# A change to a kernel

A Trainium2 kernel in raw Bass for eight cores. Each change is traced through the code before it is run; then its result is given, and at the end why.

## The inputs

From the reference program:

~~~python
kernel_name = 'mk_xattn_ffn_d4_seqx_r8_05b3f1'
~~~

The reference program's inputs, by name, type and shape, before any split over the cores:

~~~text
x: float32 [4, 256, 256]
ctx_2048: float32 [4, 256, 256]
itok_BxS_0_1023: int32 [4, 256]
itok_BxS_13_99985: int32 [4, 256]
mask_BxS2_bk0: bool [4, 256]
L0_ffn_w1: float32 [704, 256]
L0_ffn_w2: float32 [256, 704]
L0_ffn_w3: float32 [704, 256]
L1_ffn_router_w: float32 [8, 256]
L1_ffn_w1: float32 [8, 352, 256]
L1_ffn_w2: float32 [8, 256, 176]
L2_xattn_W_kvc: float32 [256, 64]
L2_xattn_W_dq: float32 [256, 96]
L2_xattn_W_uq: float32 [96, 2048]
L2_xattn_W_qr: float32 [96, 1024]
L2_xattn_W_uk: float32 [64, 2048]
L2_xattn_W_kr: float32 [64, 64]
L2_xattn_W_uv: float32 [64, 2048]
L2_xattn_W_o: float32 [2048, 256]
L2_ffn_gate_weight: float32 [32, 256]
L2_ffn_gate_up_proj: float32 [32, 192, 256]
L2_ffn_down_proj: float32 [32, 256, 96]
L3_ffn_Wq: float32 [256, 256]
L3_ffn_Wk: float32 [256, 256]
L3_ffn_Wv: float32 [256, 256]
L3_ffn_Wo: float32 [256, 256]
L3_ffn_w_ln1: float32 [256]
L3_ffn_w_ln2: float32 [256]
L3_ffn_Wr: float32 [8, 256]
L3_ffn_Wg: float32 [8, 512, 256]
L3_ffn_Wu: float32 [8, 512, 256]
L3_ffn_Wd: float32 [8, 256, 512]
~~~

## The kernel

This version passes the check below. Parts that the changes do not touch are left out, as marked.

~~~python
from contextlib import ExitStack
import numpy as np
import concourse.bass as bass
from concourse import mybir
F32 = mybir.dt.float32
BF16 = mybir.dt.bfloat16
F32R = mybir.dt.float32r
I32 = mybir.dt.int32
U8 = mybir.dt.uint8
ALU = mybir.AluOpType
ACT = mybir.ActivationFunctionType
AX = mybir.AxisListType
NCORES = 8
P = 128
B, S, D = 4, 256, 256
T = S
NT = T // P
KD = D // P
# ... lines 19 to 29 left out
SCALE2 = 1.0 / float(np.sqrt(HD2 + R2))
H3, HD3 = 16, 16
HP3 = 32
SCALE3 = 1.0 / float(np.sqrt(HD3))
VOCAB, E_TOK = 12500, 4
PAIRS = H2 // 2
QUADS = NT * H2 // 4
# ... lines 37 to 78 left out
FIRST_FILLS = (("own", 0, 4), ("rope", 0, 7), ("own", 1, 5), ("own", 2, 2), ("own", 3, 3), ("rope", 1, 6))
# ... lines 80 to 94 left out
        self.eng, self.sem, self.n = eng, sem, 0
# ... lines 96 to 100 left out
def build(nc, a, out):
    ctx = ExitStack()
    with ctx:
        def sb(name, shape, dt=F32):
            return ctx.enter_context(nc.sbuf_tensor(name, shape, dt))
        sems = {}
        def sem(name):
            if name not in sems:
                sems[name] = ctx.enter_context(nc.semaphore(name))
            return sems[name]
        def arena(name, size, whole_dt=F32):
            whole = sb(name, [P, size // 4], whole_dt)
            end = [0]
            def piece(shape, dt=whole_dt, at=None):
                n = int(np.prod(shape[1:])) * mybir.dt.size(dt) // 4
# ... lines 116 to 124 left out
        ps = ctx.enter_context(nc.psum_tensor("ps", [P, 8, 512], F32))
# ... lines 126 to 144 left out
        ctxTf = ctxT[:, :, :].rearrange("p k s -> p (k s)")
        ctx_sb = sb("ctx_sb", [P, KD, D])
        big = arena("big", 64 * 1024)
        w1T, w3T = (big([P, KD * F0]) for _ in range(2))
        w2T = big([FC0, NC0 * D])
        w1q, w3q = (big([P, KD, F0], BF16) for _ in range(2))
        w2q = big([FC0, NC0, D], BF16)
        WuqT, WukT, WuvT = big([P, H2, QC]), big([P, H2, KVC]), big([P, H2, KVC])
        Wo2 = big([P, H2, D])
        Wqr = big([QC, H2, R2])
        qs = [[big([P, 2, S], at=0 if j == 0 and p == 0 else None) for p in range(2)] for j in range(4)]
        E = [big([P, 4, S]) for _ in range(4)]
        ET = [big([P, 8, P]) for _ in range(2)]
        oT = [big([P, 8, P]) for _ in range(NT)]
        Wq3, Wk3 = (big([P, KD, H3 * HP3]) for _ in range(2))
        Wv3 = big([P, KD, D])
        Wo3 = big([P, QUADS3, D])
        wln1, wln2 = big([P, D]), big([P, D])
        v3 = big([P, NT, H3, HP3], at=0)
        kept_sg, kept_u = big([P, KEPT, T], at=16 * 1024), big([P, KEPT, T])
        rounded = arena("rounded", 41 * 1024, F32R)
        h_hi, h_lo = ([rounded([P, 2 * T]) for _ in range(2)] for _ in range(2))
        down_hi, down_lo = ([rounded([P, D]) for _ in range(DOWN_SLOTS)] for _ in range(2))
        gate_hi, gate_lo = ([rounded([P, 2 * D]) for _ in range(GATE_SLOTS)] for _ in range(2))
        absolute = rounded([P, NC0 * D], at=0)
        q_hi, q_lo = rounded([P, 4, 2, S], at=0), rounded([P, 4, 2, S])
        small = arena("small", 16 * 1024)
        xq, xqT = small([P, NT, D], BF16), small([P, KD, T], BF16)
        ctxq = small([P, KD, S], BF16)
        ctxqf = ctxq.rearrange("p k s -> p (k s)")
        sg0, h0_first = small([P, 2, F0H]), small([P, 2, F0H])
        hq = [small([P, F0], BF16) for _ in range(NT)]
        hqT = [small([FC0, NC0, P], BF16) for _ in range(NT)]
        E1, ET1 = small([P, NT, S], at=0), small([P, NT, S])
        sg4, h4 = ([small([P, T], at=0 if j == 0 and n == 0 else None) for j in range(2)] for n in range(2))
# ... lines 180 to 186 stand in the diff
        early = len(units)
        units += [raw[:, 2 * j:2 * j + 2, :].rearrange("p r n -> p (r n)") for j in range(RAW // 2)]
        before_attn3 = len(units)
        units += [big([P, UNIT], at=16 * 1024 if j == 0 else None) for j in range(4)]
        gu4_hi = [rounded([P, KD, 512], at=0 if j == 0 else None) for j in range(SPLIT4)]
        gu4_lo = [rounded([P, KD, 512]) for _ in range(SPLIT4)]
        owner = sb("owner", [P, 32], BF16)
        owners1 = sb("owners1", [P, MOES["moe1"]["E"], REST1], BF16)
        cw_parts = sb("cw_parts", [P, NT, P], BF16)
        cwT, cwT3 = sb("cwT", [P, T], BF16), sb("cwT3", [P, T], BF16)
        amc, amx = (sb(n, [P, NT * KD]) for n in ("amc", "amx"))
        ds, qs8 = (sb(n, [P, 2, NT * KD]) for n in ("ds", "qs8"))
        dsx, dsw, qsx, qsw = ds[:, 0, :], ds[:, 1, :], qs8[:, 0, :], qs8[:, 1, :]
        amc_top, amc_diag = sb("amc_top", [4, 1]), sb("amc_diag", [4, 4])
        sxw = sb("sxw", [P, NT, KD, 2])
        wsum, wmean, wscale = (sb(n, [P, 3]) for n in ("wsum", "wmean", "wscale"))
        amr, deq, qsc, gsc, usc = (sb(n, [P, NT]) for n in ("amr", "deq", "qsc", "gsc", "usc"))
        amh, qsh, dqh = (sb(n, [P, NT]) for n in ("amh", "qsh", "dqh"))
        mask_words = sb("mask_words", [P, S // 4], I32)
        mask_all = mask_words[:, :].bitcast(U8)
        maskneg = sb("maskneg", [1, S], BF16)
        valid = sb("valid", [P, 1])
        mx1, es1, rs1 = (sb(n, [P, NT]) for n in ("mx1", "es1", "rs1"))
        logit, left = (sb(n, [P, NT, 48]) for n in ("logit", "left"))
        top, pick = (sb(n, [P, NT, 8]) for n in ("top", "pick"))
        rt = sb("rt", [P, NT])
        prob_ps, rest_ps = (ps[:, 7, at:at + 64].rearrange("p (t e) -> p t e", t=NT) for at in (64, 128))
        renorm_ps, sums_ps, out_ps = (ps[:, 7, at:at + NT * 8].rearrange("p (t e) -> p t e", t=NT) for at in (192, 224, 256))
        going_on = sb("going_on", [P, NT * 8])
        inv_ps = ps[:, 7, 288:288 + NT]
        prob, cw = sb("prob", [P, NT, 32]), sb("cw", [P, NT, 32])
        router1, router2, router4 = sb("router1", [P, KD, 8]), sb("router2", [P, KD, 32]), sb("router4", [P, KD, E4])
        tok, seg = sb("tok", [P, NT], I32), sb("seg", [P, NT], I32)
        tge = sb("tge", [P, E_TOK, NT])
        segf, segl = sb("segf", [P, NT]), sb("segl", [P, NT])
        Wkvc, Wdq, Wkr = sb("Wkvc", [P, KD, KVC]), sb("Wdq", [P, KD, QC]), sb("Wkr", [KVC, R2])
        absorbed = arena("absorbed", 12 * 1024)
        Aq, Aqr = absorbed([QC, H2, P]), absorbed([QC, H2, R2])
        owners2 = absorbed([P, 32, MOES["moe2"]["F"]], BF16, at=0)
        Ak, Akr = sb("Ak", [KVC, P]), sb("Akr", [KVC, P])
        Bo = sb("Bo", [P, H2 // 2, D])
        h0 = (h0_first, Bo[:, H2 // 4:, :].rearrange("p j d -> p (j d)")[:, 0:F0].rearrange("p (a b) -> p a b", a=2))
        ctx_scaled = Bo[:, 0:2, :].rearrange("p j d -> p (j d)")
        h0f = [h.rearrange("p a b -> p (a b)") for h in h0]
        kvT = sb("kvT", [KVC, S])
        kvc = sb("kvc", [P, KD, KVC])
        KT, KT_sin = sb("KT", [P, S]), tmp[:, 0:S]
        KT_hi, KT_lo = sb("KT_hi", [P, S], F32R), sb("KT_lo", [P, S], F32R)
        qcT = sb("qcT", [QC, S])
        qcos, qsin, kidx = (sb(n, [P, S]) for n in ("qcos", "qsin", "kidx"))
        kcos, ksin = xl[:, 0, :], xl[:, 1, :]
        out01 = sb("out01", [P, NT, S], BF16)
        out01t = tmp[:, S:2 * S]
        nmx, esum, ersum = (sb(n, [P, 2, 4]) for n in ("nmx", "esum", "ersum"))
        def quad_scores(i):
            b = 2 * (i % 2)
# ... lines 243 to 249 stand in the diff
            g = w[:, 0:D].rearrange("p (k f) -> p k f", k=KD)
            return (g,) if MOES[name]["same"] else (g, w[:, D:2 * D].rearrange("p (k f) -> p k f", k=KD))
        def gate_width(n):
            return chunk_width(n) - D
        def weights_row(name):
            return cwT3 if name == "moe3" else cwT
        def owners(name, c):
            if name == "moe3":
                return owner[:, c // 2:c // 2 + 1].to_broadcast([P, P])
            if name == "moe1" and c < MOES["moe1"]["E"]:
                return owner[:, c:c + 1].to_broadcast([P, P])
            if name == "moe1":
                return owners1[:, :, :].rearrange("p e f -> p (e f)")[:, (c - MOES["moe1"]["E"]) * P:][:, 0:P]
            return owners2.rearrange("p e f -> p (e f)")[:, c * P:(c + 1) * P]
        def turned_cw(name):
            return bank16(CWT_BANK[name])[:, 2 * T:3 * T]
        def weighed(name, c):
            return ps[:, CB_BANKS[c // 2 % 3], c % 2 * T:(c % 2 + 1) * T]
        def residual(name, t):
            if name in ("attn1", "moe1"):
                return ps[:, 4 * (1 - t), 0:D]
            return ps[:, 7, t * D:(t + 1) * D]
        def cw_part(j, experts, n):
            return cw_parts[:, 0:n, 32 * j:32 * j + experts]
        def unit_parts(u):
            w = units[u % len(units)]
            return (w[:, 0:KD * 512].rearrange("p (k f) -> p k f", k=KD),
                    w[:, KD * 512:UNIT].rearrange("p (j d) -> p j d", j=2))
        block = ctx.enter_context(nc.Block())
        @block.sync
        def _(sp):
            def load(dst, name, sm):
                sp.dma_start(dst, a[name]).then_inc(sem(sm), 16)
            load(x[:, :, :], "x", "x_loaded")
            load(ctxT[:, :, :], "ctxT", "ctxT_loaded")
            load(ident16[:, :], "ident16", "consts_loaded")
            load(ident[:, :], "ident", "consts_loaded")
            load(w1T[:, :], "w1T", "w0_loaded0")
            load(w3T[:, :], "w3T", "w0_loaded1")
            load(w2T[:, :], "w2T", "w0_loaded2")
            sp.dma_start(mask_words[:, :], a["mask"].partition_broadcast(P).rearrange("p o t -> p (o t)")
                         ).then_inc(sem("mask_loaded"), 16)
            load(ctx_sb[:, :, :], "ctx", "ctx_loaded")
            load(tok[:, :], "tok", "tokens_loaded")
            load(seg[:, :], "seg", "tokens_loaded")
            load(WuqT, "WuqT", "query_loaded")
            load(WukT, "WukT", "query_loaded")
            for dst, n in ((WuvT, "WuvT"), (Wqr, "Wqr"), (Wkvc[:, :, :], "Wkvc"),
                           (Wdq[:, :, :], "Wdq"), (Wkr[:, :], "Wkr"), (qcos[:, :], "qcos"), (qsin[:, :], "qsin"),
                           (kcos, "kcos"), (ksin, "ksin"), (kidx[:, :], "kidx"), (Wo2, "Wo2")):
                load(dst, n, "attn2_loaded")
            load(router1[:, :, :], "router1", "routers_loaded")
# ... lines 302 to 308 stand in the diff
                    sp.wait_ge(sem("down_split"), n - RAW + 1)
                sp.dma_start(raw[:, n % RAW, 0:chunk_width(n)], a[f"{name}_w"][c]).then_inc(sem(f"raw{n % RAW}_loaded"), 16)
            for n in range(LOADED_FIRST):
                load_chunk(n)
            sp.wait_ge(sem("Aq_ready"), 2)
            sp.wait_ge(sem("Bo_ready"), 4)
            sp.wait_ge(sem("Aqr_ready"), 1)
            for dst, n in ((Wq3, "Wq3"), (Wk3, "Wk3"), (Wv3, "Wv3"), (Wo3, "Wo3")):
                load(dst, n, "attn3_loaded")
            for dst, n in ((wln1, "wln1"), (wln2, "wln2")):
                sp.dma_start(dst, a[n].partition_broadcast(P).rearrange("p o t -> p (o t)")).then_inc(sem("attn3_loaded"), 16)
            for n in range(LOADED_FIRST, CHUNKS):
                load_chunk(n)
            for u in range(UNITS):
                if u == 0:
                    sp.wait_ge(sem("attn2_y_ready"), QUADS)
                elif u == early:
                    sp.wait_ge(sem("down_split"), CHUNKS)
                elif u == before_attn3:
                    sp.wait_ge(sem("attn_o_done"), QUADS + QUADS3)
                elif u >= len(units):
                    sp.wait_ge(sem("down_done"), CHUNKS + u - len(units) + 1)
                sp.dma_start(units[u % len(units)], a["moe4_w"][u]).then_inc(sem(f"unit{u % len(units)}_loaded"), 16)
            sp.wait_ge(sem("out_ready"), 1)
            sp.dma_start(out, xn[:, 0, :]).then_inc(sem("stored"), 16)
            sp.wait_ge(sem("stored"), 16)
        @block.gpsimd
        def _(pool):
            G = nc.gpsimd
            def inverse_root(name, to=rstd, n=NT):
                pool.wait_ge(sem("var_ready"), NORM[name] + 1)
                G.tensor_tensor(to[:, 0:n], rtmp[:, 0:n], neghalf[:, 0:n], ALU.pow).then_inc(sem("rstd_ready"), 1)
            def low_gate(n):
                width = gate_width(n)
                pool.wait_ge(sem("gate_hi_made"), n + 1)
                G.tensor_tensor(gate_lo[n % GATE_SLOTS][:, 0:width], raw[:, n % RAW, 0:width],
                                gate_hi[n % GATE_SLOTS][:, 0:width].bitcast(F32), ALU.subtract).then_inc(sem("gate_split"), 1)
            def low_down(n):
                pool.wait_ge(sem("down_hi_made"), n + 1)
                G.tensor_tensor(down_lo[n % DOWN_SLOTS], raw[:, n % RAW, gate_width(n):chunk_width(n)],
                                down_hi[n % DOWN_SLOTS].bitcast(F32), ALU.subtract).then_inc(sem("down_split"), 1)
            def first_low(n):
                for k in range(n, n + GATE_SLOTS):
                    low_gate(k)
                low_down(n)
            def low_parts(name, stop):
                m = MOES[name]
                for n in range(m["first"], m["first"] + m["N"]):
# ... lines 357 to 381 left out
            for n, (_, j, _) in enumerate(ACT_FILLS):
                pool.wait_ge(sem("q_own_saved"), n + 1)
                q1 = qs[j][0][KVC:P, :, :]
                G.tensor_tensor(q1, q1, qcos[KVC:P, :].unsqueeze(1).to_broadcast([P - KVC, 2, S]), ALU.mult
# ... lines 386 to 414 left out
        def _(act):
# ... lines 416 to 451 left out
            def absolute_sum(j):
                rows, n = ws[j].shape
# ... lines 454 to 456 left out
                A.activation(absolute[0:rows, 0:n], ws[j], ACT.Abs, accum_out=wsum[0:rows, j:j + 1]).then_inc(sem("wsum_ready"), 1)
            def to_whole(j):
                rows = ws[j].shape[0]
                A.activation(ws[j], ws[j], ACT.Identity, bias=rounding[0:rows, 0:1], scale=wscale[0:rows, j:j + 1]
# ... lines 461 to 499 left out
            for t in range(NT):
                act.wait_ge(sem("Aq_ready"), t + 1)
                some = slice(t * H2 // 2, (t + 1) * H2 // 2)
# ... lines 503 to 552 left out
            def query_hi(g):
                for hp in (2 * g, 2 * g + 1):
                    act.wait_ge(sem("q2_ready"), hp + 1)
                    if hp >= 4:
                        act.wait_ge(sem("attn_s_ready"), NT * (hp - 4) // 2 + NT)
                    A.copy(q_hi[:, hp % 4, :, :], qs[hp % 4][0]).then_inc(sem("q2_hi_ready"), 1)
            def move_turned2(p):
# ... lines 560 to 562 left out
                half = slice(1, 2) if p >= SHARE_FROM else slice(0, 2)
                A.copy(ET[p % 2][:, 4 * half.start:8, :].rearrange("p j t -> p (j t)"),
# ... lines 565 to 574 left out
            for i in range(QUADS + 3):
                if SHARE_FROM <= i - 2 < QUADS:
                    move_turned2(i - 2)
                if i < QUADS:
                    act.wait_ge(sem("attn_max_ready"), i + 1)
                    for h in range(4):
                        score = head_scores(i, h)
# ... lines 582 to 585 left out
                    move_turned2(i - 2)
                p = i - 3
                if 0 <= p < QUADS:
                    g, tt = p // 2, p % 2
                    act.wait_ge(sem("attn_o_done"), p + 1)
                    A.copy(oT[tt][:, 2 * g:2 * g + 2, :].rearrange("p j t -> p (j t)"), ps[:, 6, tt * T:(tt + 1) * T]
                           ).then_inc(sem("attn2_oT_ready"), 1)
                if i in (0, 2, 4):
                    query_hi(i // 2 + 1)
                if QUADS <= i + 1 < QUADS + GATE_SLOTS:
                    if i + 1 == QUADS:
                        act.wait_ge(sem("attn_s_ready"), QUADS)
                    high_gate(MOES["moe2"]["first"] + i + 1 - QUADS)
            m2 = MOES["moe2"]
            high_down(m2["first"])
            act.wait_ge(sem("q_filled"), len(ALL_FILLS))
            A.copy(owners2, owner[:, :].unsqueeze(2).to_broadcast([P, 32, MOES["moe2"]["F"]])).then_inc(sem("owners2_made"), 1)
            save_x("moe2")
            move_xnT("moe2")
            split_xT("moe2")
            route_exp("moe2", 32)
            moe_silu("moe2")
            save_x("moe3")
            split_xT("moe3")
            moe_silu("moe3")
            def high_part4(u):
                act.wait_ge(sem(f"unit{u % len(units)}_loaded"), 16 * (u // len(units) + 1))
                if u >= SPLIT4:
                    act.wait_ge(sem("gu_ready"), CHUNKS + u - SPLIT4 + 1)
                A.copy(gu4_hi[u % SPLIT4], unit_parts(u)[0]).then_inc(sem("gu4_hi_made"), 1)
            act.wait_ge(sem("down_done"), CHUNKS)
            high_part4(0)
            high_part4(1)
            save_x("ln3", 1)
            A.copy(xl[:, 0, :], ps[:, 0, 0:D]).then_inc(sem("xl_saved"), 1)
            move_xnT("attn3")
            def move_keys(i):
                act.wait_ge(sem("attn3_q_moved"), i + 1)
                if i >= 2:
                    act.wait_ge(sem("attn_s_ready"), QUADS + i - 1)
                A.copy(k3[i % 2], ps[:, 6 + i % 2, P:P + S]).then_inc(sem("attn3_k_moved"), 1)
            def move_o3(p):
                act.wait_ge(sem("attn_o_done"), QUADS + p + 1)
                if p >= 2:
                    act.wait_ge(sem("attn3_y_ready"), p - 1)
                A.copy(o3T[p % 2], ps[:, 6, 0:P]).then_inc(sem("attn3_oT_ready"), 1)
            move_keys(0)
            high_part4(2)
            move_keys(1)
            high_part4(3)
            def exp3(i):
                act.wait_ge(sem("attn_max_ready"), QUADS + i + 1)
                for h in range(4):
                    hh = 4 * i + h
                    score = head_scores(i, h)
                    ins = A.activation(score, score, ACT.Exp, bias=nmx[:, i % 2, h:h + 1], scale=-1.0,
                                       accum_out=es3[:, hh:hh + 1])
                ins.then_inc(sem("attn_e_ready"), 1)
            def move_turned3(p):
                act.wait_ge(sem("attn_e_turned"), QUADS + p + 1)
                if p >= 2:
                    act.wait_ge(sem("attn_o_done"), QUADS + p - 1)
                A.copy(ET[p % 2][:, 4:8, :].rearrange("p j t -> p (j t)"), ps[:, 5, :]).then_inc(sem("attn_et_act"), 1)
            exp3(0)
            exp3(1)
            move_keys(2)
            move_keys(3)
            for p in range(QUADS3):
                if p >= 2:
                    move_o3(p - 2)
                if p + 1 == QUADS3 - 1:
                    exp3(p + 1)
                move_turned3(p)
                if 2 <= p + 1 < QUADS3 - 1:
                    exp3(p + 1)
            move_o3(QUADS3 - 2)
            move_o3(QUADS3 - 1)
            act.wait_ge(sem("xn_ready"), XN_ALL["moe4"])
            A.copy(xl[:, 0, :], ps[:, 7, 0:D]).then_inc(sem("xl_saved"), 1)
# ... lines 665 to 682 left out
        def _(pe):
# ... lines 684 to 690 left out
            def idle_products(name):
                bank, n = IDLE[name]
                for _ in range(n):
# ... lines 694 to 933 left out
            for i in range(QUADS + 4):
                if i < QUADS:
# ... lines 936 to 940 left out
                    for h in range(4):
                        o = head_scores(i, h)
# ... lines 943 to 947 left out
                    ins.then_inc(sem("attn_s_ready"), 1)
# ... lines 949 to 951 left out
                if 0 <= p < QUADS:
# ... lines 953 to 959 left out
                    for h in range(4):
                        for c in range(KD):
                            j = (h % 2) * KD + c
                            ins = pe.transpose(ps[:, 4 + h // 2, j * P:(j + 1) * P], E[p % 4][:, h, c * P:(c + 1) * P],
                                               ident[:, :])
                    ins.then_inc(sem("attn_e_turned"), 1)
                p = i - 3
                if 0 <= p < QUADS:
                    tt = p % 2
                    pe.wait_ge(sem("attn_et_act"), p + 1)
                    if p >= SHARE_FROM:
                        pe.wait_ge(sem("attn2_et_dve"), p - SHARE_FROM + 1)
                    if p >= 1:
                        pe.wait_ge(sem("attn2_oT_ready"), p)
                    turned = ET[tt].rearrange("p (h c) t -> p h c t", c=KD)
                    for e in range(2):
                        o = ps[e * KVC:(e + 1) * KVC, 6, tt * T:(tt + 1) * T].rearrange("p (j t) -> p j t", t=P)
                        for c in range(KD):
                            ins = pe.matmul(o, kvc[:, c, :], turned[:, e::2, c, :], start=(c == 0), stop=(c == KD - 1))
                    ins.then_inc(sem("attn_o_done"), 1)
                if i == Y_FROM:
                    pe.wait_ge(sem("q_fill_read"), len(DVE_FILLS))
                    residual_first(x, NT)
                for p in range(i - 3) if i == Y_FROM else range(i - 4, i - 3):
                    if i >= Y_FROM and p < QUADS:
                        tt = p % 2
                        pe.wait_ge(sem("attn2_oT_ready"), p + 1)
                        for k in (p // 2 * 2, p // 2 * 2 + 1):
                            ins = pe.matmul(ps[:, 7, tt * D:(tt + 1) * D], oT[tt][:, k, :], Bo[:, k, :], start=False,
                                            stop=False, skip_group_check=True)
                        ins.then_inc(sem("attn2_y_ready"), 1)
            idle_products("moe2")
            turn_xn("moe2")
            router("moe2", router2, 32)
            moe_matmuls("moe2")
            idle_products("moe3")
            turn_xn("moe3")
            moe_matmuls("moe3")
            pe.wait_ge(sem("attn3_loaded"), 16 * 6)
            idle_products("attn3")
            turn_xn("attn3")
            wait_xnT("attn3")
            pe.wait_ge(sem("x_saved"), SAVED["ln3"] + 1)
            def queries_keys(i):
                if i >= 2:
                    pe.wait_ge(sem("attn3_k_moved"), i - 1)
                rows = slice(i * P, (i + 1) * P)
                bank = 6 + i % 2
                for o, w, tokens in ((ps[:, bank, 0:P], Wq3, P), (ps[:, bank, P:P + S], Wk3, S)):
                    for k in range(KD):
                        ins = pe.matmul(o, w[:, k, rows], xnT[:, k, 0:tokens], start=(k == 0), stop=(k == KD - 1))
                ins.then_inc(sem("attn3_qk_ready"), 1)
            queries_keys(0)
            queries_keys(1)
            pe.wait_ge(sem("xl_saved"), 1)
            def scores3(i):
                if i >= 2:
                    pe.wait_ge(sem("attn3_p_ready"), i - 1)
# ... lines 1018 to 1026 stand in the diff
                        ins = pe.matmul(ps[:, 4, t * D:(t + 1) * D], xnT[:, k, t * P:(t + 1) * P], Wv3[:, k, :],
                                        start=(k == 0), stop=(k == KD - 1))
                ins.then_inc(sem("attn3_v_ready"), 1)
            def turn_probs3(p):
                pe.wait_ge(sem("attn3_p_ready"), p + 1)
                if p == 0:
                    pe.wait_ge(sem("attn3_v_moved"), 1)
                else:
                    pe.wait_ge(sem("attn_et_act"), QUADS + p)
                    pe.wait_ge(sem("attn3_et_dve"), p)
                for h in range(4):
                    for c in range(KD):
                        j = (h % 2) * KD + c
                        ins = pe.transpose(ps[:, 4 + h // 2, j * P:(j + 1) * P], E[p % 4][:, h, c * P:(c + 1) * P], ident[:, :])
                ins.then_inc(sem("attn_e_turned"), 1)
            def outputs3(p):
                pe.wait_ge(sem("attn_et_act"), QUADS + p + 1)
                pe.wait_ge(sem("attn3_et_dve"), p + 1)
                if p == 0:
                    pe.wait_ge(sem("attn3_k_moved"), QUADS3)
                    residual_first(xl, 1)
                else:
                    pe.wait_ge(sem("attn3_oT_ready"), p)
                for h in range(4):
                    for c in range(KD):
                        ins = pe.matmul(ps[h * HP3:(h + 1) * HP3, 6, 0:P], v3[:, c, 4 * p + h, :], ET[p % 2][:, h * KD + c, :],
                                        start=(c == 0), stop=(c == KD - 1))
                ins.then_inc(sem("attn_o_done"), 1)
            def project3(p):
                pe.wait_ge(sem("attn3_oT_ready"), p + 1)
                pe.matmul(ps[:, 7, 0:D], o3T[p % 2], Wo3[:, p, :], start=False, stop=False, skip_group_check=True
                          ).then_inc(sem("attn3_y_ready"), 1)
            scores3(0)
            scores3(1)
            values3()
            queries_keys(2)
            queries_keys(3)
            for i in range(2, QUADS3 + 2):
                turn_probs3(i - 2)
                if i < QUADS3:
                    scores3(i)
                    outputs3(i - 2)
                if 3 <= i <= QUADS3:
                    project3(i - 3)
            for p in range(QUADS3 - 2, QUADS3):
                outputs3(p)
                project3(p)
            idle_products("moe4")
            turn_xn("moe4", 1)
            router("moe4", router4, E4, 1)
            def gate_up4(u):
                if u >= SLOT_BANKS4:
                    pe.wait_ge(sem("h4_made"), u - SLOT_BANKS4 + 1)
                pe.wait_ge(sem("gu4_split"), u + 1)
                passes = [(v, w, k) for v, w in ((x_hi, gu4_hi), (x_lo, gu4_hi), (x_hi, gu4_lo)) for k in range(KD)]
                for i, (v, w, k) in enumerate(passes):
                    ins = pe.matmul(ps[:, u % SLOT_BANKS4, :], v[:, k, 0:P], w[u % SPLIT4][:, k, :], start=(i == 0),
                                    stop=(i == len(passes) - 1))
                ins.then_inc(sem("gu_ready"), 1)
            def turn_h4(u):
                pe.wait_ge(sem("h4_made"), u + 1)
                if u >= 2:
                    pe.wait_ge(sem("moe4_hT_ready"), u - 1)
                for j in range(2):
                    ins = pe.transpose(ps[:, 3 + u % 2, j * P:(j + 1) * P], h4[u % 2][:, j * P:(j + 1) * P], ident[:, :])
                ins.then_inc(sem("moe4_h_turned"), 1)
            def down4(u):
                _, d = unit_parts(u)
# ... lines 1095 to 1113 left out
        def _(dve):
            ch = Chain(dve, sem("dve_steps"))
            V = nc.vector
            def norm_stats(name, src, square=False, tiles=range(NT)):
# ... lines 1118 to 1123 left out
                some = slice(tiles.start, tiles.stop)
# ... lines 1125 to 1150 left out
            def split_xT(name, tiles=NT):
                some = slice(0, tiles * P)
# ... lines 1153 to 1160 left out
            def round_fp8(dst, v, scratch):
# ... lines 1162 to 1167 left out
                return V.tensor_tensor(dst, v, scratch, ALU.subtract)
            def groups(v):
                return v.rearrange("p (g n) -> p g n", n=P)
            def spread(v):
                return v.unsqueeze(2).to_broadcast([P, NT * KD, P])
# ... lines 1173 to 1203 left out
            ch.do(V.tensor_tensor(sxw[:, :, :, :], dsx.rearrange("p (t k) -> p t k", k=KD).unsqueeze(3).to_broadcast([P, NT, KD, 2]),
                                  dsw.rearrange("p (k n) -> p k n", k=KD).unsqueeze(1).to_broadcast([P, NT, KD, 2]), ALU.mult))
# ... lines 1206 to 1246 left out
            V.tensor_copy(owners1[:, :, :], owner[:, 0:MOES["moe1"]["E"]].unsqueeze(2).to_broadcast([P, MOES["moe1"]["E"], REST1])
# ... lines 1248 to 1259 left out
            for t in range(NT):
                b = 4 * (1 - t)
                one = slice(t, t + 1)
# ... lines 1263 to 1333 left out
            def normed_cw(name, E_, miss, n):
# ... lines 1335 to 1341 left out
                spread_rt = inv_ps[:, 0:n].unsqueeze(2).to_broadcast([P, n, E_])
# ... lines 1343 to 1358 left out
            def route_top2(name, n=NT):
# ... lines 1360 to 1370 left out
                V.tensor_tensor(prob[:, 0:n, 0:E_], lg, top[:, 0:n, 0:1].to_broadcast([P, n, E_]), ALU.subtract
# ... lines 1372 to 1376 left out
            def route_threshold(name):
# ... lines 1378 to 1385 left out
                V.tensor_tensor(prob[:, :, :], lg, rt[:, :].unsqueeze(2).to_broadcast([P, NT, E_]), ALU.subtract
# ... lines 1387 to 1393 left out
                spread_rt = inv_ps.unsqueeze(2).to_broadcast([P, NT, E_])
# ... lines 1395 to 1404 left out
                ch.do(V.tensor_tensor(renorm_ps, top[:, :, :], inv_ps.unsqueeze(2).to_broadcast([P, NT, 8]), ALU.mult))
# ... lines 1406 to 1415 left out
            def moe_hidden(name):
                m = MOES[name]
                for i in range(pairs(name)):
                    n, some = PAIRED[name] + i, min(2, m["N"] - 2 * i)
                    prod = ps[:, CB_BANKS[i % 3], 0:some * T]
                    kept = slice(2 * i % KEPT, 2 * i % KEPT + some)
# ... lines 1422 to 1454 left out
            def masked(i, left_out, scale):
                for h in range(4):
                    score = head_scores(i, h)
# ... lines 1458 to 1463 left out
            def read_rope(j, bank, hps):
                for hp in hps:
                    if hp >= 4:
                        dve.wait_ge(sem("q2_ready"), hp - 3)
                    for h in range(2):
                        rows = slice(h * R2, (h + 1) * R2)
                        ins = V.tensor_tensor(qs[hp % 4][1][KVC:P, h, :], ps[rows, bank, hp % 2 * S:(hp % 2 + 1) * S],
                                              qsin[rows, :], ALU.mult)
# ... lines 1472 to 1475 left out
            def read_fill2(f):
                kind, j, bank = f
                dve.wait_ge(sem("q_filled"), ALL_FILLS.index(f) + 1)
                if kind == "own":
                    if j >= 4:
                        dve.wait_ge(sem("q2_split"), j - 3)
                    ins = V.tensor_tensor(qs[j % 4][0], ps[:, bank, :].rearrange("p (h s) -> p h s", s=S),
                                          qcos[:, :].unsqueeze(1).to_broadcast([P, 2, S]), ALU.mult)
# ... lines 1484 to 1493 left out
            own0, rope0, own1, _, _, rope1 = FIRST_FILLS
# ... lines 1495 to 1508 left out
            for i in range(QUADS + 2):
                if i < QUADS:
                    dve.wait_ge(sem("attn_s_ready"), i + 1)
                    masked(i, out01[:, i % 2, :], SCALE2)
                p = i - 1
                if 0 <= p < QUADS:
                    dve.wait_ge(sem("attn_e_ready"), p + 1)
                    ch.do(V.reciprocal(ersum[:, p % 2, :], esum[:, p % 2, :]))
                    ch.sync()
                    if p >= 4:
                        dve.wait_ge(sem("attn_e_turned"), p - 3)
                    V.tensor_tensor(E[p % 4], quad_scores(p), ersum[:, p % 2, :].unsqueeze(2).to_broadcast([P, 4, S]), ALU.mult
                                    ).then_inc(sem("attn2_p_ready"), 1)
                for f in FILLS.get(i, ()):
                    read_fill2(f)
                p = i - 2
                if SHARE_FROM <= p < QUADS:
                    dve.wait_ge(sem("attn_e_turned"), p + 1)
                    dve.wait_ge(sem("attn_o_done"), p - 1)
                    V.tensor_copy(ET[p % 2][:, 0:4, :].rearrange("p j t -> p (j t)"), ps[:, 4, :]).then_inc(sem("attn2_et_dve"), 1)
            dve.wait_ge(sem("attn2_y_ready"), QUADS)
            layernorm("moe2")
            move_xnT("moe2")
            split_xT("moe2")
            route_threshold("moe2")
            moe_hidden("moe2")
            layernorm("moe3")
            split_xT("moe3")
            moe_hidden("moe3")
            def after_moe3(t):
                return residual("ln3", t)
            norm_stats("ln3", after_moe3)
            dve.wait_ge(sem("rstd_ready"), NORM["ln3"] + 1)
            ch.do(V.tensor_tensor(rtmp[:, :], rstd[:, :], rstd[:, :], ALU.mult))
            ch.sync()
            ch.do(V.tensor_tensor(rtmp[:, :], rtmp[:, :], mv[:, :, 1], ALU.mult))
            ch.sync()
            V.tensor_scalar(rtmp[:, :], rtmp[:, :], LN_EPS, None, ALU.add).then_inc(sem("var_ready"), 1)
            for t in range(NT):
                ch.do(V.tensor_scalar(ps[:, t, 0:D], after_moe3(t), mv[:, t, 0:1], rstd[:, t:t + 1], ALU.subtract, ALU.mult))
            ch.sync()
            dve.wait_ge(sem("attn3_loaded"), 16 * 6)
            normed("attn3", lambda t: V.scalar_tensor_tensor(xn[:, t, :], ps[:, t, 0:D], rstd2[:, t:t + 1], wln1,
                                                             ALU.mult, ALU.mult))
            move_xnT("attn3")
            def move_queries(i):
# ... lines 1555 to 1563 stand in the diff
            move_queries(0)
            def row_max3(i):
                dve.wait_ge(sem("attn_s_ready"), QUADS + i + 1)
                masked(i, causal01[:, :], SCALE3)
            def probs3(p):
                heads = slice(4 * p, 4 * p + 4)
                dve.wait_ge(sem("attn_e_ready"), QUADS + p + 1)
                ch.do(V.reciprocal(rs3[:, heads], es3[:, heads]))
                ch.sync()
                V.tensor_tensor(E[p % 4], quad_scores(p), rs3[:, heads].unsqueeze(2).to_broadcast([P, 4, S]), ALU.mult
                                ).then_inc(sem("attn3_p_ready"), 1)
            def move_turned3(p):
                dve.wait_ge(sem("attn_e_turned"), QUADS + p + 1)
                if p >= 2:
                    dve.wait_ge(sem("attn_o_done"), QUADS + p - 1)
                V.tensor_copy(ET[p % 2][:, 0:4, :].rearrange("p j t -> p (j t)"), ps[:, 4, :]).then_inc(sem("attn3_et_dve"), 1)
            move_queries(1)
            row_max3(0)
            row_max3(1)
            dve.wait_ge(sem("attn3_v_ready"), 1)
            V.tensor_copy(v3[:, :, :, 0:HD3], ps[:, 4, :].rearrange("p (t h d) -> p t h d", t=NT, d=HD3)
                          ).then_inc(sem("attn3_v_moved"), 1)
            for p in range(QUADS3):
                if p + 1 == QUADS3 - 1:
                    row_max3(p + 1)
                probs3(p)
                if p == 0:
                    move_queries(2)
                    move_queries(3)
                elif p + 1 < QUADS3 - 1:
                    row_max3(p + 1)
                if p < QUADS3 - 2:
                    move_turned3(p)
            move_turned3(QUADS3 - 2)
            move_turned3(QUADS3 - 1)
            dve.wait_ge(sem("attn3_y_ready"), QUADS3)
# ... lines 1600 to 1623 left out
def _shared(i):
    c = np.ascontiguousarray
    def inner(w):
        w = np.swapaxes(w, -1, -2)
        s = w.shape
        return c(np.swapaxes(w.reshape(*s[:-2], s[-2] // P, P, s[-1]), -3, -2))
    def chunks(g, u, d):
        side = [inner(w.reshape(-1, P, D)).reshape(-1, P, D) for w in (g, u) if w is not None]
        return c(np.concatenate(side + [np.swapaxes(d, 1, 2).reshape(-1, P, D)], 2))
    def unit_chunks(g, u, d):
        side = [inner(w.reshape(UNITS, 2 * P, D)) for w in (g, u)]
        gu = np.concatenate(side, 3).reshape(UNITS, P, -1)
        down = np.swapaxes(d, 1, 2).reshape(UNITS, 2, P, D).transpose(0, 2, 1, 3).reshape(UNITS, P, -1)
        return c(np.concatenate([gu, down], 2))
    def heads(w, h):
        return c(w.reshape(w.shape[0], h, -1).transpose(2, 1, 0))
    def padded(w):
        some = np.zeros((*w.shape[:-1], H3, HP3), w.dtype)
        some[..., :HD3] = w.reshape(*w.shape[:-1], H3, HD3)
        return c(some.reshape(*w.shape[:-1], -1))
    def rows1(w):
        return w.reshape(-1, D)[ORDER1]
    ctx, w1 = i["ctx_2048"], i["L1_ffn_w1"]
    return {
        "w1T": inner(i["L0_ffn_w1"]).reshape(P, -1), "w3T": inner(i["L0_ffn_w3"]).reshape(P, -1),
        "w2T": c(i["L0_ffn_w2"].T.reshape(NC0, FC0, D).transpose(1, 0, 2)).reshape(FC0, -1),
        "router1": inner(i["L1_ffn_router_w"]), "router2": inner(i["L2_ffn_gate_weight"]), "router4": inner(i["L3_ffn_Wr"]),
        "moe1_w": chunks(rows1(w1[:, :w1.shape[1] // 2]), rows1(w1[:, w1.shape[1] // 2:]),
                         np.swapaxes(rows1(np.swapaxes(i["L1_ffn_w2"], 1, 2)).reshape(1, -1, D), 1, 2)),
        "moe2_w": chunks(i["L2_ffn_gate_up_proj"][:, :96], i["L2_ffn_gate_up_proj"][:, 96:], i["L2_ffn_down_proj"]),
        "moe3_w": chunks(ctx, None, ctx), "moe4_w": unit_chunks(i["L3_ffn_Wg"], i["L3_ffn_Wu"], i["L3_ffn_Wd"]),
        "Wkvc": inner(i["L2_xattn_W_kvc"].T), "Wdq": inner(i["L2_xattn_W_dq"].T),
        "WuqT": heads(i["L2_xattn_W_uq"], H2), "WukT": heads(i["L2_xattn_W_uk"], H2), "WuvT": heads(i["L2_xattn_W_uv"], H2),
        "Wqr": i["L2_xattn_W_qr"].reshape(QC, H2, R2), "Wkr": i["L2_xattn_W_kr"],
        "Wo2": c(i["L2_xattn_W_o"].reshape(H2, HD2, D).transpose(1, 0, 2)),
# ... lines 1659 to 1665 stand in the diff
def _rotation(positions):
    half = R2 // 2
    inv_freq = 1.0 / 10000.0 ** (np.arange(half, dtype=np.float32) / half)
    ang = (positions.astype(np.float32)[None, :] * inv_freq[:, None]).astype(np.float32)
    cos, sin = np.ones((P, S), np.float32), np.empty((P, S), np.float32)
    cos[KVC:], sin[:] = np.tile(np.cos(ang), (2, 1)), np.tile(np.sin(ang), (4, 1))
    return cos, sin
def _own(i, core):
    c = np.ascontiguousarray
    b, half = core // HALVES, core % HALVES
    order = [half, 1 - half]
    positions = np.arange(S).reshape(HALVES, P)[order].reshape(-1)
    def tiles(v):
        return c(np.swapaxes(v.reshape(HALVES, P, *v.shape[1:])[order], 0, 1))
    qcos, qsin = _rotation(positions)
    kcos, ksin = _rotation(np.arange(S))
    ctx = i["ctx_2048"][b]
    return {
        "x": tiles(i["x"][b]), "tok": tiles(i["itok_BxS_13_99985"][b]), "seg": tiles(i["itok_BxS_0_1023"][b]),
        "ctx": c(ctx.reshape(KD, P, D).transpose(1, 0, 2)),
        "ctxT": c(ctx.T.reshape(KD, P, S).transpose(1, 0, 2)),
        "mask": c(i["mask_BxS2_bk0"][b]).reshape(1, S).view(np.int32),
        "qcos": qcos, "qsin": qsin, "kcos": kcos, "ksin": ksin,
        "causal01": (positions[None, :] > positions[:P, None]).astype(mybir.dt.np(BF16)),
    }
def kernel(**inputs):
    import concourse.bacc as bacc
    from concourse.bass_utils import run_bass_kernel_spmd
    i = {k: np.asarray(v) for k, v in inputs.items()}
    shared = _shared(i)
    maps = [{f"in_{k}": np.ascontiguousarray(v) for k, v in {**shared, **_own(i, core)}.items()} for core in range(NCORES)]
    nc = bacc.Bacc("TRN2", target_bir_lowering=False, num_devices=NCORES)
    aps = {k[3:]: nc.dram_tensor(k, v.shape, mybir.dt.from_np(v.dtype), kind="ExternalInput").ap() for k, v in maps[0].items()}
    out = nc.dram_tensor("out", (P, D), F32, kind="ExternalOutput").ap()
    build(nc, aps, out)
    got = run_bass_kernel_spmd(nc, maps, core_ids=list(range(NCORES)))
    return np.stack([got.results[core]["out"] for core in range(NCORES)]).reshape(B, S, D)
~~~

## The check

Each version is built for the chip and then run in the instruction-level simulator with its race detector on. The run must end, and the outputs must be finite and agree with the reference within bounds. A version can fail by a data race, a semaphore race, a deadlock, NaN or inf, wrong values, a read of memory that it has not written, or a refusal by the build. The simulator fills memory that was never written with NaN and refuses most reads of bytes that still belong to an earlier tile.

## Change 1, to the kernel above

~~~diff
--- before.py
+++ after.py
@@ -180,7 +180,7 @@
         hT4 = [small([P, 2, P], at=10 * 1024 if j == 0 else None) for j in range(2)]
         o3T = [small([P, P]) for _ in range(2)]
         k3 = [small([P, S], at=0 if j == 0 else None) for j in range(2)]
-        q3 = [small([P, 4, P]) for _ in range(2)]
+        q3 = [small([P, P]) for _ in range(2)]
         raw = sb("raw", [P, RAW, 3 * D])
         UNIT = KD * 512 + 2 * D
         units = [big([P, UNIT], at=4 * 1024), big([P, UNIT]), big([P, UNIT], at=40 * 1024)]
@@ -243,7 +243,6 @@
             return ps[:, b:b + 2, :].rearrange("p a (h s) -> p (a h) s", h=2)
         def head_scores(i, h):
             return ps[:, 2 * (i % 2) + h // 2, (h % 2) * S:(h % 2 + 1) * S]
-        own_rows = sb("own_rows", [P, 4])
         causal01 = sb("causal01", [P, S], BF16)
         es3, rs3 = sb("es3", [P, H3]), sb("rs3", [P, H3])
         def gate_parts(name, w):
@@ -302,7 +301,6 @@
             load(router2[:, :, :], "router2", "routers_loaded")
             load(router4[:, :, :], "router4", "routers_loaded")
             load(causal01[:, :], "causal01", "causal_loaded")
-            load(own_rows[:, :], "own_rows", "causal_loaded")
             def load_chunk(n):
                 name, c = chunk_moe(n)
                 if n >= RAW:
@@ -1018,9 +1016,9 @@
                 pe.wait_ge(sem("attn3_k_moved"), i + 1)
                 for h in range(4):
                     o = head_scores(i, h)
-                    ins = pe.matmul(o, q3[i % 2][:, h, :], k3[i % 2], start=True, stop=True)
+                    rows = slice(h * HP3, (h + 1) * HP3)
+                    ins = pe.matmul(o, q3[i % 2][rows, :], k3[i % 2][rows, :], start=True, stop=True)
                 ins.then_inc(sem("attn_s_ready"), 1)
-            pe.wait_ge(sem("causal_loaded"), 32)
             def values3():
                 for t in range(NT):
                     for k in range(KD):
@@ -1555,9 +1553,8 @@
                 dve.wait_ge(sem("attn3_qk_ready"), i + 1)
                 if i >= 2:
                     dve.wait_ge(sem("attn_s_ready"), QUADS + i - 1)
-                V.tensor_tensor(q3[i % 2], ps[:, 6 + i % 2, 0:P].unsqueeze(1).to_broadcast([P, 4, P]),
-                                own_rows[:, :].unsqueeze(2).to_broadcast([P, 4, P]), ALU.mult).then_inc(sem("attn3_q_moved"), 1)
-            dve.wait_ge(sem("causal_loaded"), 32)
+                V.tensor_copy(q3[i % 2], ps[:, 6 + i % 2, 0:P]).then_inc(sem("attn3_q_moved"), 1)
+            dve.wait_ge(sem("causal_loaded"), 16)
             ch.do(V.tensor_scalar(causal01[:, :], causal01[:, :], NEG, None, ALU.mult))
             ch.do(V.memset(v3, 0.0))
             ch.sync()
@@ -1659,7 +1656,6 @@
         "Wq3": padded(inner(i["L3_ffn_Wq"])), "Wk3": padded(inner(i["L3_ffn_Wk"])), "Wv3": inner(i["L3_ffn_Wv"]),
         "Wo3": c(padded(i["L3_ffn_Wo"]).T.reshape(QUADS3, P, D).transpose(1, 0, 2)),
         "wln1": i["L3_ffn_w_ln1"].reshape(1, D), "wln2": i["L3_ffn_w_ln2"].reshape(1, D),
-        "own_rows": np.repeat(np.eye(4, dtype=np.float32), HP3, 0),
         "ident": np.eye(P, dtype=np.float32), "ident16": np.eye(P).astype(mybir.dt.np(BF16)),
         "kidx": np.tile(np.arange(S, dtype=np.float32), (P, 1)),
     }
~~~

### Trace

1. The hunks in order.
 - `q3` shrinks from `small([P, 4, P])` to `small([P, P])`, two slots in the `small` arena behind `k3`.
 - The buffer `own_rows` (`[P, 4]` F32) is dropped.
 - Its load on SP, with 16 increments of `causal_loaded`, is dropped.
 - `scores3` now takes `q3[i % 2][rows, :]` and `k3[i % 2][rows, :]` with `rows = slice(h * HP3, (h + 1) * HP3)`. It writes `head_scores(i, h)` in banks 0 to 3. PE's `wait_ge(sem("causal_loaded"), 32)` goes.
 - `move_queries` becomes a `tensor_copy` from bank 6 or 7, and DVE's wait on `causal_loaded` falls to 16.
 - The host entry `own_rows` goes.

2. Arena offsets. `k3` starts at 0 with two pieces of S*4 = 1024 bytes, so it covers 0..2048. Before, `q3` took two pieces of 4*128*4 = 2048 bytes, 2048..6144. Now it takes two of 512 bytes, 2048..3072. The new range lies inside the old one. In the printed lines no `small(...)` piece follows `q3` without an `at`; the next allocation is `raw = sb(...)`. `hT4` restarts at 10 KiB and `o3T` follows it, both before `k3`. No piece is shifted, and space only falls.

3. Semaphore `causal_loaded`. Could the new 16 be short or unreachable? One load remains in the print, `load(causal01[:, :], "causal01", "causal_loaded")`, worth 16. The old 32 equalled the two printed loads, so no hidden third load fits a count where 32 meant all landed. With a single DMA on the semaphore, `dve.wait_ge(sem("causal_loaded"), 16)` means its full completion. DVE then rewrites `causal01` in place. Other waits on this name in left-out lines cannot be seen.

4. The removed PE wait. Does PE read anything that it guarded? None is `causal01` or `own_rows` itself; `E`, made from scores that DVE masks with `causal01`, is covered by `attn3_p_ready`. `q3` is covered through `attn3_k_moved`, since ACT's `move_keys` first waits for `attn3_q_moved` at i + 1. Nothing on PE loses its guard.

5. Leftover reads of `own_rows`. The printed users were the multiply, the load and the host table, and all three go together. `_shared` and the load list stay matched. This closes.

6. The copy into `q3`. `V.tensor_copy(q3[i % 2], ps[:, 6 + i % 2, 0:P])` has shapes [128,128] to [128,128] and one PSUM input, which VectorE may read. Trips:
 - i = 0 waits `attn3_qk_ready` >= 1 and writes slot 0.
 - i = 1 waits 2 and writes slot 1.
 - i = 2 waits 3 and also `attn_s_ready` >= QUADS + 1, the end of `scores3(0)`, the last reader of slot 0.
 - i = 3 waits 4 and QUADS + 2, the end of `scores3(1)`.
 ACT reads the same bank only after `attn3_q_moved` >= i + 1, so ACT and DVE are not in bank 6 or 7 together here. PE refills bank 6 for i = 2 only after `attn3_k_moved` >= 1. This closes.

7. Arithmetic of the new product. Before, plane h of `q3` was the queries times `own_rows`, where `np.repeat(np.eye(4), HP3, 0)` is 1 on partitions 32h..32h+31 and 0 elsewhere. A contraction over 128 partitions thus gave the sum over those 32. Now the contraction covers just those 32. The padding columns of `Wq3` and `Wk3` are zero, so heads of 16 in slots of 32 stay right. The output stays [128, 256], half a bank. The values would agree if every write landed intact.

8. Operand legality. Stationary and moving operands start together at partition 0, 32, 64 or 96, with 32 rows. Output starts at partition 0 with M = 128. Those are allowed tile positions: row h*32, column 0. No refusal follows from this.

9. Accumulate flags. Each product is `start=True, stop=True`. Product h = 1 clears the bits of the bank that h = 0 wrote, but clears no data, and nothing accumulates on these scores. This closes as a flag question.

10. Which banks do the four row tiles hit? `head_scores(i, h)` is `ps[:, 2 * (i % 2) + h // 2, (h % 2) * S:(h % 2 + 1) * S]`.
 - i = 0: h = 0, row tile 0, bank 0, columns 0..255. h = 1, row tile 32, bank 0, columns 256..511. h = 2, row tile 64, bank 1, columns 0..255. h = 3, row tile 96, bank 1, columns 256..511.
 - i = 1: the same pairs in banks 2 and 3.
 - i = 2 returns to banks 0 and 1, and the last, i = 3, to banks 2 and 3.
 So on every trip h = 0 and h = 1 write one bank from two row tiles, over all four partition quadrants, and h = 2 and h = 3 do the same in the next bank.

11. Does anything separate those two writes? The loop is
 `for h in range(4): ... ins = pe.matmul(o, q3[i % 2][rows, :], k3[i % 2][rows, :], start=True, stop=True)`
 with a single `ins.then_inc(sem("attn_s_ready"), 1)` after it. No wait stands between h = 0 and h = 1. In the Trainium skill's "TensorE: Matmul & The Clock Gate", matmuls on distinct row groups run concurrently, with starts about 4 ns apart, while the 256 columns take over 100 ns even warm. Their order of start and end is kept, but they overlap.

12. Does disjointness of columns excuse the overlap? In the Trainium skill's "PSUM — Partial Sum Buffer", different column tiles may share a bank at one time but different row tiles may not, and software must synchronise them. Two TensorE writes from different row tiles into one bank and quadrant were measured to raise the collision error at four or more fp32 columns, and 256 is far beyond that. The protection is by bank and quadrant, not by address. The old form used all 128 rows for each head, so each product occupied every row group and no two were separate row tiles. The mask was what made the shared bank safe.

13. Do the neighbours hit this too? `outputs3` writes `ps[h * HP3:(h + 1) * HP3, 6, 0:P]` from full 128-row operands: those are column tiles on disjoint partitions, the permitted form. `project3` and `values3` use full rows. Between `scores3(0)` and `scores3(1)`, h = 3 in bank 1 meets h = 0 in bank 2, different banks. The fault is confined to the pairs inside `scores3`.

14. Weighing. Buffers, counts, load removal, values and operand starts all close. What remains is an unordered pair of PE writes into bank 0 by heads 0 and 1 of `scores3(0)`, repeated on each later pair, present on every schedule. The one uncertainty is whether the checker models row tiles within PE's own stream. The forecast is a PSUM bank conflict, first met at head 1 of `scores3(0)`, with no deadlock or refusal ahead of it.

Verdict before the run: it fails with a data race (chance of passing: 17 in 100).

### Result

The version failed with a data race.

~~~text
PsumBankConflict: PSUM bank conflict (core 0): PE WRITE(ps) and the earlier PE WRITE(ps) both use PSUM bank 0, partitions 0-31, and nothing orders them: the earlier instruction is PE instruction #1271 and engine PE is only synchronized with PE instructions through #1266. PSUM collision: two Tensor Engine matmuls from different row tiles (stationary operands at SBUF partitions 0 and 32, tiling mode 32x128) write the same PSUM bank quadrant (partitions 0-127 and 0-127) without ordering. The PE array runs different row tiles of one tiling mode concurrently; on trn2 this is NRT error 1004 (PSUM_COLLISION) at 4 or more fp32 columns per matmul and silently wrong sums at 1-2 columns.
Prior Instruction I-2915 :  PE Matmult wait:S[attn3_k_moved]>=1 out=[dt.float32@ps_set:[[4096, 128], [1, 256]]] in=[dt.float32@small_set:[[4096, 32], [1, 256]], dt.float32@small_set+512:[[4096, 32], [1, 128]]] start_tensor_calc=True stop_tensor_calc=True tile_size=(32, 128) tile_position=(0, 0) 
Current Instruction I-2916 :  PE Matmult out=[dt.float32@ps_set+256:[[4096, 128], [1, 256]]] in=[dt.float32@small_set+131072:[[4096, 32], [1, 256]], dt.float32@small_set+131584:[[4096, 32], [1, 128]]] start_tensor_calc=True stop_tensor_calc=True tile_size=(32, 128) tile_position=(32, 0) 
~~~

## Trying a fix

Steps 10 and 11 found this: I-2915 is head 0 of `scores3(0)` at row tile 0, and I-2916 is head 1 at row tile 32, columns 256 onward of bank 0. Heads 2 and 3 repeat it in bank 1. Each odd head needs a wait for the preceding even head.

~~~diff
--- before.py
+++ after.py
@@ -1018,5 +1018,9 @@
                     o = head_scores(i, h)
                     rows = slice(h * HP3, (h + 1) * HP3)
+                    if h % 2 == 1:
+                        pe.wait_ge(sem("attn2_y_ready"), QUADS + 2 * i + h // 2 + 1)
                     ins = pe.matmul(o, q3[i % 2][rows, :], k3[i % 2][rows, :], start=True, stop=True)
+                    if h % 2 == 0:
+                        ins.then_inc(sem("attn2_y_ready"), 1)
                 ins.then_inc(sem("attn_s_ready"), 1)
             def values3():
~~~

Reusing `attn2_y_ready` needs no extra semaphore. Its PE loop ends at QUADS; heads 0 and 2 then raise it to QUADS + 2i + 1 and QUADS + 2i + 2, which heads 1 and 3 await. The old waits for QUADS stay safe because PE makes the new increments after those they count. Heads 1 and 2 use different banks. The risk is a left-out increment or wait on that semaphore, likely absent. Chance of passing: 89 in 100.

The patched version passed the check.

The pass confirms that a wait between the two heads of a bank ends the conflict, and that the counts on `attn2_y_ready` hold in the simulator; the patched version was not run on a chip. It cures the fault and keeps the change's small `q3`. It gives up the overlap of those two heads and, as head 2 is issued behind head 1's wait, that of heads 0 and 2. The forecast guessed at left-out lines for other uses of the semaphore.

## Why change 1 failed

The deciding rule is in the Trainium skill's "PSUM — Partial Sum Buffer": different row tiles may not write one bank quadrant at the same time, and software has to order them. In the passing kernel, `q3` masked by `own_rows` kept all 128 rows in each product, so there were no separate row tiles.

A chip would be harmed: the skill gives error 1004 at four or more fp32 columns. This kernel was not run on one.

The trace in hindsight. Steps 10 to 12 decided it, and they hold: the bank of each head, the missing wait, and the row-tile rule. Step 14 left open whether the checker follows row tiles within PE's own stream; the result settles that it does. Step 3 rests partly on left-out lines, since other waits on `causal_loaded` could not be seen; the patched version ran to its end with the count of 16. Step 8 expected no build refusal, and the simulator did reach the matmuls. The value argument of step 7 was not tested by the failing run, which stopped earlier; the patched version keeps those row slices and its outputs agreed with the reference.

To carry over. When a masked full-height matmul is replaced by matmuls on 32-row slices, write down the row tile and PSUM bank of each one, and check that no two different row tiles of one tiling mode share a bank quadrant without a wait or an explicit drain between them, even at disjoint columns.
